# A change to a kernel

A Trainium2 kernel in raw Bass. Each change is traced through the code before it is run; then its result is given, and at the end why.

## The inputs

From the reference program:

~~~python
kernel_name = 'mk_audio_tower_d1_tok_audfeat256_r4_2fc61b'
~~~

The reference program's inputs, by name, type and shape:

~~~text
x: float32 [64, 125, 64]
L0_tok_A_log: float32 [3, 64, 64]
L0_tok_D: float32 [3, 64]
L0_tok_W_dbc: float32 [3, 129, 64]
L0_tok_W_dt: float32 [3, 64, 1]
L0_tok_b_dt: float32 [3, 64]
L0_attn_wqv_w: float32 [1536, 64]
L0_attn_wqv_b: float32 [1536]
L0_attn_wk: float32 [8, 64]
L0_attn_fanin_w: float32 [64, 64]
L0_attn_fanin_b: float32 [64]
L0_ffn_router_w1: float32 [64, 32]
L0_ffn_router_b1: float32 [32]
L0_ffn_router_w2: float32 [32, 6]
L0_ffn_router_b2: float32 [6]
L0_ffn_expert_w1: float32 [6, 64, 64]
L0_ffn_expert_b1: float32 [6, 64]
L0_ffn_expert_w2: float32 [6, 64, 64]
L0_ffn_expert_b2: float32 [6, 64]
L0_ffn_expert_w3: float32 [6, 64, 64]
L0_ffn_expert_b3: float32 [6, 64]
~~~

## The kernel

This version passes the check below. Parts that the changes do not touch are left out, as marked.

~~~python
import concourse.bass as bass
from concourse import mybir
from contextlib import ExitStack
# ... lines 4 to 17 stand in the diff
NHP = 4
NE = 6
TT = 4 * T
EPS = 1e-5
def build(nc, d, out):
    F = mybir.dt.float32
    BF = mybir.dt.bfloat16
# ... lines 25 to 30 left out
    with ctx:
        def sb(name, shape, dt=F, stack=ctx):
            return stack.enter_context(nc.sbuf_tensor(name, shape, dt))
        def sem(name):
            return ctx.enter_context(nc.semaphore(name))
        h_tok = sb("h_tok", [128, HALF])
        mean_w = sb("mean_w", [128, 128])
        ident = sb("ident", [128, 128])
        w_q = sb("w_q", [128, 2, NHP, 128])
# ... lines 40 to 46 stand in the diff
        w_fan = sb("w_fan", [128, 128])
        b_fan = sb("b_fan", [128, 1])
        w_r1 = sb("w_r1", [128, 64])
        b_r1 = sb("b_r1", [64, 1])
        w_r2 = sb("w_r2", [64, 2 * NE])
# ... lines 52 to 54 left out
        b_e1 = sb("b_e1", [128, NE // 2])
        w_e2 = sb("w_e2", [128, NE // 2, 128])
        b_e2 = sb("b_e2", [128, NE // 2])
        w_e3 = sb("w_e3", [128, NE // 2, 128])
# ... lines 59 to 97 stand in the diff
        cent = sb("cent", [128, HALF])
        sq = sb("sq", [128, HALF])
        rstd = sb("rstd", [128, HALF])
        scores = sb("scores", [128, 2, BATCH, 32])
# ... lines 102 to 111 left out
        v_all = sb("v_all", [128, BATCH, 2, 2, D], F, vals)
        sig = sb("sig", [128, 2, 512], F, vals)
        gated = sb("gated", [128, HB, 32], F, vals)
# ... lines 115 to 125 left out
        eo = sb("eo", [TT, 3, NE * D])
        mix = sb("mix", [TT, 16, D])
        fin = sb("fin", [TT, 16, D])
        P = ctx.enter_context(nc.psum_tensor("P", [128, 8, 512], F))
        x_first = sem("x_first")
        x_rest = sem("x_rest")
# ... lines 132 to 134 left out
        delta_bcast = sem("delta_bcast")
        dx_bcast = sem("dx_bcast")
        exp_done = sem("exp_done")
        u_done = sem("u_done")
        scan_done = sem("scan_done")
        prod_done = sem("prod_done")
        reduce_done = sem("reduce_done")
        y_copy = sem("y_copy")
        pooled = sem("pooled")
        split_done = sem("split_done")
        decay_zero = sem("decay_zero")
        proj_done = sem("proj_done")
        proj_evac = sem("proj_evac")
        act_pre = sem("act_pre")
        dve_pre = sem("dve_pre")
# ... lines 150 to 155 stand in the diff
        q_ready = sem("q_ready")
        k_proj = sem("k_proj")
        k_ready = sem("k_ready")
        diff_dve = sem("diff_dve")
# ... lines 160 to 179 left out
        e12_relu = sem("e12_relu")
        e3_done = sem("e3_done")
        e3_used = sem("e3_used")
        mixing = sem("mixing")
# ... lines 184 to 191 stand in the diff
        D_SP0, D_LOST, D_DELTA, D_DX = range(1, 5)
        PER_DVE = 4
        def wait(eng, s, v):
            if isinstance(v, int) and v <= 0:
                return
            eng.wait_ge(s, v)
        def flat(t3, l, c):
            return t3[:, c, :] if l == 0 else t3[:, :, :].rearrange("p (c two) n -> p c (two n)", two=2)[:, c, :]
        def schedule(eng, step):
            for l in range(LAYERS):
                last = CH[l] - 1
                step((l, 0, 0), None if l == 0 else (l - 1, CH[l - 1] - 1, 1), (l, 1, 1))
                if last - 1 > 2:
                    with eng.Fori(0, (last - 1) // 2) as pair:
# ... lines 206 to 208 left out
                elif last > 1:
                    step((l, 1, 1), (l, 0, 0), (l, 2, 0))
                    step((l, 2, 0), (l, 1, 1), (l, 3, 1))
                step((l, last, 1), (l, last - 1, 0), (l + 1, 0, 0) if l + 1 < LAYERS else None)
# ... lines 213 to 217 left out
        def wait_diff(eng, i):
            eng.wait_ge(diff_pool if BY_POOL[i] else diff_dve, made[i])
        def wait_dist(eng, i):
            if i >= 0:
# ... lines 222 to 228 stand in the diff
        block = ctx.enter_context(nc.Block())
        def difference(engine, eng, i, tile):
            hg, t, s, hp = tile
            wait_dist(eng, i - RD)
            q = q_all[:, hp, s * HALF:(s + 1) * HALF].rearrange("p (b t) -> p b t", t=T)
            k = k_all[:, hp, s * HALF:(s + 1) * HALF].rearrange("p (b t) -> p b t", t=T)[:, :, t:t + 1].broadcast_to([128, HB, T])
# ... lines 235 to 241 stand in the diff
            sp.dma_start(a_neg[:], d["a_log"]).then_inc(w_loaded, 16)
            sp.dma_start(sel_red[:], d["sel_red"]).then_inc(w_loaded, 16)
# ... lines 244 to 250 stand in the diff
                k = BASE[l] + c
                wait(sp, dx_bcast, PAIRS * (k - 1))
# ... lines 253 to 265 stand in the diff
        @block.scalar
        def _(act):
            act.wait_ge(const_done, 1)
# ... lines 269 to 315 stand in the diff
            def step(chunk, prev, nxt):
                l, c, slot = chunk
                k = BASE[l] + c
                if isinstance(c, int) and c == 0:
# ... lines 320 to 333 stand in the diff
            act.wait_ge(const_done, 2)
            schedule(act, step)
            finish(LAYERS - 1, CH[-1] - 1, 1)
            act.wait_ge(weights_loaded, 16 * len(LATER))
# ... lines 338 to 347 left out
            for i in range(16):
                hp, s, c = i // 4, i // 2 % 2, i % 2
                act.wait_ge(q_proj, i + 1)
                nc.scalar.activation(q_all[:, hp, s * HALF + c * COLS:s * HALF + (c + 1) * COLS], P[:, 4 + i % 4, 0:COLS], ACT.Identity,
                                     bias=b_q[:, hp:hp + 1]).then_inc(q_ready, 1)
            def exps(hg):
                act.wait_ge(dist_used, len(TILES) // 2 * (hg + 1))
                act.wait_ge(pad_zero, 2)
                for i in range(4):
                    s, c = i // 2, i % 2
                    nc.scalar.activation(scores[:, hg, 32 * s + 16 * c:32 * s + 16 * c + 16, 0:T],
                                         P[:, 4 * hg + i, 0:COLS].rearrange("p (b t) -> p b t", t=T), ACT.Exp, scale=-0.125).then_inc(scores_exp, 1)
            for i in range(len(TILES)):
                if not BY_DVE[i]:
                    wait_diff(act, i)
                    wait(act, dist_used, i - RD + 1)
                    nc.scalar.activation(dist[:, i % RD, :], diff[:, i % RD, :], ACT.Abs).then_inc(dist_act, 1)
# ... lines 365 to 367 left out
            for c in range(2):
                act.wait_ge(o_done, c + 1)
                nc.scalar.activation(sig[:, c, :], P[:, 4 + c, :], ACT.Sigmoid, scale=1.702).then_inc(sig_done, 1)
            norm(1)
            for c in range(2):
                act.wait_ge(r1_done, c + 1)
                nc.scalar.activation(rh[:, c * COLS:(c + 1) * COLS], P[0:64, 4 + c, 0:COLS], ACT.Relu, bias=b_r1[:, 0:1]).then_inc(rh_ready, 1)
            act.wait_ge(route, 3)
            nc.scalar.activation(prob[:], logit[:], ACT.Exp).then_inc(route_exp, 1)
            act.wait_ge(route, 6)
            nc.scalar.activation(gate[:], prob[:], ACT.Exp).then_inc(route_exp, 1)
            for i in range(24):
                layer, pair, s, c = i // 12, i // 4 % 3, i // 2 % 2, i % 2
                act.wait_ge(e12_done, i + 1)
                nc.scalar.activation((h2 if layer else h1)[:, pair, s, c * COLS:(c + 1) * COLS], P[:, i % 4, 0:COLS], ACT.Relu,
                                     bias=(b_e2 if layer else b_e1)[:, pair:pair + 1]).then_inc(e12_relu, 1)
        @block.vector
        def _(dve):
            dve.wait_ge(w_loaded, 128)
            nc.vector.tensor_scalar(out=a_neg[:], in0=a_neg[:], scalar1=80.0, scalar2=None, op0=ALU.min).then_inc(const_done, 1)
            dve.wait_ge(a_exp, 1)
# ... lines 389 to 405 stand in the diff
                prelude(0, 0, 0, part)
            dve.wait_ge(x_rest, 16)
            def finish(l, c, slot):
# ... lines 409 to 447 stand in the diff
            def norm(n, x, dst, after):
                for c in range(2):
                    cols = slice(c * COLS, (c + 1) * COLS)
                    dve.wait_ge(ln["mean"], 2 * n + c + 1)
                    nc.vector.tensor_tensor(out=cent[:, cols], in0=x[:, cols], in1=P[:, c, 0:COLS], op=ALU.subtract).then_inc(ln["cent"], 1)
                for c in range(2):
                    cols = slice(c * COLS, (c + 1) * COLS)
                    dve.wait_ge(ln["var"], 2 * n + c + 1)
                    nc.vector.tensor_scalar(out=rstd[:, cols], in0=P[:, 2 + c, 0:COLS], scalar1=EPS, scalar2=None, op0=ALU.add).then_inc(ln["eps"], 1)
                for c in range(2):
                    cols = slice(c * COLS, (c + 1) * COLS)
                    dve.wait_ge(ln["sd"], 2 * n + c + 1)
                    nc.vector.reciprocal(sq[:, cols], rstd[:, cols]).then_inc(ln["rstd"], 1)
                    dve.wait_ge(ln["rstd"], 2 * n + c + 1)
# ... lines 462 to 468 stand in the diff
            dve.wait_ge(ln["out"], 2)
            nc.vector.tensor_tensor(out=res[:, :].rearrange("p (b t) -> p b t", t=T), in0=h_tok[:, :].rearrange("p (b t) -> p b t", t=T),
                                    in1=normed[:, :, 0:T], op=ALU.add).then_inc(h_ready, 1)
            for hp in range(NHP):
                for i in range(4):
                    dve.wait_ge(k_proj, i + 1)
                    nc.vector.tensor_scalar(out=k_all[:, hp, i * COLS:(i + 1) * COLS], in0=P[:, i, 0:COLS], scalar1=w_k[:, hp:hp + 1], scalar2=None,
                                            op0=ALU.mult).then_inc(k_ready, 1)
            dve.wait_ge(k_ready, 16)
            dve.wait_ge(q_ready, 16)
            def soft(hg):
# ... lines 480 to 483 left out
                nc.vector.tensor_scalar(out=esum[:, hg, :], in0=esum[:, hg, :], scalar1=1.0, scalar2=None, op0=ALU.add).then_inc(softmax, 1)
# ... lines 485 to 487 left out
                nc.vector.tensor_scalar(out=esum[:, hg, :], in0=esum[:, hg, :], scalar1=key_rows[:, 0:1], scalar2=None, op0=ALU.mult).then_inc(softmax, 1)
                dve.wait_ge(softmax, 6 * hg + 4)
                nc.vector.tensor_tensor(out=sc, in0=sc, in1=esum[:, hg, :].unsqueeze(2).broadcast_to([128, BATCH, 32]), op=ALU.mult).then_inc(softmax, 1)
                dve.wait_ge(softmax, 6 * hg + 5)
                nc.vector.transpose(scores_t[:, hg, :, :].rearrange("p b t -> p (b t)"), sc.rearrange("p b t -> p (b t)")).then_inc(softmax, 1)
            def size(i):
                if i >= 0 and BY_DVE[i]:
                    wait_diff(dve, i)
                    wait(dve, dist_used, i - RD + 1)
# ... lines 497 to 506 left out
            for i in range(32):
                dve.wait_ge(v_proj, i + 1)
                nc.vector.tensor_tensor(out=v_all[:, 2 * i:2 * i + 2, :, :, :].rearrange("p b f g w -> p b (f g w)"), in0=P[:, i % 4, :].rearrange("p (b n) -> p b n", b=2),
                                        in1=b_v[:, :].unsqueeze(1).broadcast_to([128, 2, 256]), op=ALU.add).then_inc(v_ready, 1)
            for c in range(2):
                dve.wait_ge(sig_done, c + 1)
                nc.vector.tensor_tensor(out=gated[:, 16 * c:16 * c + 16, :].rearrange("p b t -> p (b t)"), in0=P[:, 4 + c, :], in1=sig[:, c, :], op=ALU.mult).then_inc(gated_done, 1)
            dve.wait_ge(h_ready, 1)
            for c in range(2):
                cols = slice(c * COLS, (c + 1) * COLS)
                dve.wait_ge(fan_done, c + 1)
                nc.vector.scalar_tensor_tensor(out=h_att[:, cols], in0=P[:, 6 + c, 0:COLS], scalar=b_fan[:, 0:1], in1=res[:, cols], op0=ALU.add, op1=ALU.add).then_inc(att_done, 1)
# ... lines 519 to 525 left out
            def per_expert(v):
                return v.unsqueeze(2).broadcast_to([TT, 16, NE])
            dve.wait_ge(r2_done, 1)
            chained(nc.vector.tensor_tensor(out=logit[:], in0=P[0:TT, 7, 0:96].rearrange("p (k e) -> p k e", e=NE),
                                            in1=b_r2[:, :].unsqueeze(1).broadcast_to([TT, 16, NE]), op=ALU.add))
            chained(nc.vector.reduce_max(stat[:, 0, :], logit[:], AX.X))
            chained(nc.vector.tensor_tensor(out=logit[:], in0=logit[:], in1=per_expert(stat[:, 0, :]), op=ALU.subtract))
# ... lines 533 to 535 left out
            chained(nc.vector.tensor_tensor(out=prob[:], in0=prob[:], in1=per_expert(stat[:, 2, :]), op=ALU.mult))
            for n, op in ((0, ALU.is_ge), (1, ALU.is_gt)):
                for e in range(NE):
                    chained(nc.vector.tensor_tensor(out=beats[:, n, :, e * NE:(e + 1) * NE], in0=prob[:], in1=prob[:, :, e:e + 1].broadcast_to([TT, 16, NE]), op=op))
                chained(nc.vector.tensor_tensor(out=beats[:, n, :, :], in0=beats[:, n, :, :], in1=lower[:, n, :, :].rearrange("p a b -> p (a b)").unsqueeze(1).broadcast_to([TT, 16, NE * NE]), op=ALU.mult))
            chained(nc.vector.tensor_tensor(out=beats[:, 0, :, :], in0=beats[:, 0, :, :], in1=beats[:, 1, :, :], op=ALU.add))
# ... lines 542 to 544 left out
            chained(nc.vector.tensor_tensor(out=gate[:], in0=gate[:], in1=rank[:], op=ALU.mult))
            chained(nc.vector.reduce_sum(stat[:, 3, :], gate[:], AX.X))
            chained(nc.vector.reciprocal(stat[:, 0, :], stat[:, 3, :]))
            chained(nc.vector.tensor_tensor(out=gate[:], in0=gate[:], in1=per_expert(stat[:, 0, :]), op=ALU.mult))
            def experts(v):
                return v.rearrange("p (e o) -> p e o", e=NE)
            def weigh(i):
                dve.wait_ge(e3_used, i + 1)
                nc.vector.tensor_tensor(out=experts(eo[:, i % 3, :]), in0=experts(eo[:, i % 3, :]), in1=gate[:, i, :].unsqueeze(2).broadcast_to([TT, NE, D]),
                                        op=ALU.mult).then_inc(mixing, 1)
# ... lines 555 to 557 left out
            for i in range(16):
                dve.wait_ge(e3_done, i + 1)
                wait(dve, mixed, i - 2)
                nc.vector.tensor_tensor(out=eo[:, i % 3, :], in0=P[0:TT, 4 + i % 3, 0:NE * D], in1=b_e3[:], op=ALU.add).then_inc(e3_used, 1)
# ... lines 562 to 570 left out
            for c in range(2):
                for s in range(2):
                    def tiles(t3):
                        return t3[:, 8 * c:8 * c + 8, :].rearrange("p (k s) (j l) -> p s k j l", s=2, j=4)[:, s, :, :, :]
                    last = nc.vector.tensor_tensor(out=tiles(fin), in0=tiles(mix), in1=P[0:TT, c, :].rearrange("p (k j s l) -> p s k j l", k=4, j=4, s=2)[:, s, :, :, :], op=ALU.add)
            last.then_inc(final, 1)
        @block.gpsimd
        def _(pool):
            def step(chunk, prev, nxt):
# ... lines 580 to 592 stand in the diff
            for i, tile in enumerate(TILES):
                if BY_POOL[i]:
                    difference(nc.gpsimd, pool, i, tile).then_inc(diff_pool, 1)
        @block.tensor
        def _(pe):
            pe.wait_ge(w_loaded, 128)
# ... lines 599 to 605 stand in the diff
                            pe.wait_ge(pooled, BASE[l - 1] + 2 * c + 2)
                        wait(pe, act_pre, PER_ACT * k)
                    elif part == 1:
# ... lines 609 to 639 stand in the diff
                l, c, slot = chunk
                k = BASE[l] + c
                pe.wait_ge(parts_loaded, NDMA * (k + 1))
                for q in range(PAIRS):
                    G = PAIRS * k + q
                    el = q // 2
# ... lines 646 to 666 stand in the diff
                    pe.wait_ge(ready, count)
                    nc.tensor.matmul(P[:, c, 0:COLS], mean_w[:], x[:, c * COLS:(c + 1) * COLS], start=True, stop=True).then_inc(ln["mean"], 1)
                for c in range(2):
                    pe.wait_ge(ln["sq"], 2 * n + c + 1)
                    nc.tensor.matmul(P[:, 2 + c, 0:COLS], mean_w[:], sq[:, c * COLS:(c + 1) * COLS], start=True, stop=True).then_inc(ln["var"], 1)
            norm(0, h_tok, y_copy, NCH)
            pe.wait_ge(ln["out"], 2)
            for i in range(4):
                s, c = i // 2, i % 2
                nc.tensor.matmul(P[:, i, 0:COLS], sel_k[:, s, :], normed[:, 16 * c:16 * c + 16, 0:T], start=True, stop=True).then_inc(k_proj, 1)
            for i in range(16):
                hp, s, c = i // 4, i // 2 % 2, i % 2
                wait(pe, q_ready, i - 3)
                nc.tensor.matmul(P[:, 4 + i % 4, 0:COLS], w_q[:, s, hp, :], normed[:, 16 * c:16 * c + 16, 0:T], start=True, stop=True).then_inc(q_proj, 1)
            pe.wait_ge(k_ready, 16)
            for i, (hg, t, s, hp) in enumerate(TILES):
                if i == len(TILES) // 2:
                    pe.wait_ge(q_ready, 16)
                wait_dist(pe, i)
                lo_row = 64 * (hp % 2)
                for c in range(2):
# ... lines 688 to 693 stand in the diff
                wait(pe, v_ready, i - 3)
                for b in (2 * i, 2 * i + 1):
                    for h4 in range(4):
                        last = nc.tensor.matmul(P[32 * h4:32 * h4 + 32, i % 4, 256 * (b % 2):256 * (b % 2) + 256], normed[:, b % HB, :], w_v[:, b // HB, h4, :],
                                                start=True, stop=True, tile_position=(0, 32 * h4))
                last.then_inc(v_proj, 1)
# ... lines 700 to 702 left out
            for b32 in range(HB):
                for s in range(2):
                    b = s * HB + b32
                    for n, (f, hg) in enumerate(((0, 0), (0, 1), (1, 0), (1, 1))):
                        last = nc.tensor.matmul(P[64 * s:64 * s + 64, 4 + b32 // 16, 32 * (b32 % 16):32 * (b32 % 16) + 32], v_all[:, b, f, hg, :],
                                                (scores if f else scores_t)[:, hg, b, :], start=(n == 0), stop=(n == 3), tile_position=(0, 64 * s))
                if b32 % 16 == 15:
                    last.then_inc(o_done, 1)
# ... lines 711 to 718 left out
            for k in range(8):
                last = nc.tensor.matmul(P[0:TT, 7, 2 * NE * k:2 * NE * (k + 1)], rh[:, TT * k:TT * (k + 1)], w_r2[:], start=True, stop=True)
            last.then_inc(r2_done, 1)
            for i in range(24):
                layer, pair, s, c = i // 12, i // 4 % 3, i // 2 % 2, i % 2
                cols = slice(c * COLS, (c + 1) * COLS)
                wait(pe, e12_relu, max(i - 3, i - 11 if layer else 0))
# ... lines 726 to 728 left out
            for i in range(16):
                k, s = i // 2, i % 2
                wait(pe, e3_used, i - 2)
                for pair in range(NE // 2):
                    last = nc.tensor.matmul(P[0:TT, 4 + i % 3, 128 * pair:128 * pair + 128], h2[:, pair, s, TT * k:TT * (k + 1)], w_e3[:, pair, :], start=True, stop=True)
                last.then_inc(e3_done, 1)
            for k in range(8):
                nc.tensor.transpose(P[0:TT, k // 4, 128 * (k % 4):128 * (k % 4) + 128], h_att[:, TT * k:TT * (k + 1)], ident[:]).then_inc(back, 1)
def lay_out(i):
    f = np.float32
    e = np.arange(D)
    def chan(a):
        a = np.asarray(a)
# ... lines 742 to 749 stand in the diff
        for s in range(2):
            rows = half_of == s
            for part, block in ((0, wd[1:65]), (1, wd[65:129])):
                w[rows, l, part, 64 * s:64 * s + 64] = chan(block.T)[rows]
            w[np.ix_(rows, [l], [2], rows)] = chan(wd[0])[rows][:, None, None, None]
    o["w_ssm"] = w
    v = np.zeros((128, LAYERS, 2), f)
    o["skip_w"] = np.zeros((128, LAYERS, 128), f)
    for l in range(LAYERS):
        v[:, l, 0] = chan(i["L0_tok_W_dt"][l][:, 0])
        v[:, l, 1] = chan(i["L0_tok_b_dt"][l])
        o["skip_w"][np.arange(128), l, np.arange(128)] = chan(i["L0_tok_D"][l])
    o["vecs"] = v
    al = np.asarray(i["L0_tok_A_log"]).transpose(2, 0, 1)
    o["a_log"] = np.concatenate([al, al], axis=0)
    wq = np.asarray(i["L0_attn_wqv_w"]).reshape(3, 4, 2, D, D)
    o["w_q"] = np.zeros((128, 2, NHP, 128), f)
    o["w_v"] = np.zeros((128, 2, 4, 2, 2, D), f)
    wv = np.asarray(i["L0_attn_wqv_w"]).reshape(3, 2, 4, D, D)[1:]
    o["w_e1"] = np.zeros((128, 2, NE // 2, 128), f)
    o["w_r1"] = np.zeros((128, 2, 32), f)
    o["w_fan"] = np.zeros((2, D, 128), f)
    for s in range(2):
        rows = half_of == s
        o["w_q"][rows, s] = chan(wq[0].transpose(3, 0, 1, 2).reshape(D, NHP, 128))[rows]
        o["w_v"][rows, s] = chan(wv.transpose(4, 2, 0, 1, 3))[rows]
        o["w_e1"][rows, s] = chan(np.asarray(i["L0_ffn_expert_w1"]).transpose(1, 0, 2).reshape(D, NE // 2, 128))[rows]
        o["w_r1"][rows, s] = chan(i["L0_ffn_router_w1"])[rows]
        o["w_fan"][s][:, rows] = chan(i["L0_attn_fanin_w"])[rows].T
    o["w_v"] = o["w_v"].reshape(128, 2, 4, 256)
    o["w_r1"] = o["w_r1"].reshape(128, 64)
    o["w_fan"] = o["w_fan"].reshape(128, 128)
    bq = np.asarray(i["L0_attn_wqv_b"]).reshape(3, 4, 128)
    o["b_q"] = bq[0].T
    o["w_k"] = np.asarray(i["L0_attn_wk"]).reshape(4, 128).T
    bv = np.asarray(i["L0_attn_wqv_b"]).reshape(3, 2, 4, 1, D)[1:].transpose(2, 3, 0, 1, 4)
    o["b_v"] = np.broadcast_to(bv, (4, 32, 2, 2, D)).reshape(128, 256)
    o["b_fan"] = chan(i["L0_attn_fanin_b"])[:, None]
    o["b_r1"] = np.tile(np.asarray(i["L0_ffn_router_b1"]), 2)[:, None]
# ... lines 789 to 791 left out
    o["w_r2"] = o["w_r2"].reshape(64, 2 * NE)
    o["b_r2"] = np.broadcast_to(np.asarray(i["L0_ffn_router_b2"]), (TT, NE))
    for n in (2, 3):
        w = np.zeros((2, D, NE // 2, 2, D), f)
        for e in range(NE):
            w[e % 2, :, e // 2, e % 2] = i[f"L0_ffn_expert_w{n}"][e]
        o[f"w_e{n}"] = w.reshape(128, NE // 2, 128)
    for n in (1, 2):
        o[f"b_e{n}"] = np.asarray(i[f"L0_ffn_expert_b{n}"]).reshape(NE // 2, 128).T
    o["b_e3"] = np.broadcast_to(np.asarray(i["L0_ffn_expert_b3"]).reshape(1, NE * D), (TT, NE * D))
    return o
def constants():
# ... lines 804 to 806 left out
    for h in range(2):
        for el in range(16):
            s[h, :, el, h, el] = 1.0
    o["sel_red"] = s.reshape(128, 16, 32)
    o["neg_id"] = -np.eye(128, dtype=f).astype(np.dtype("bfloat16"))
    b = np.zeros((3, 2, 16, 16, 2, 64), f)
    for h in range(2):
        for el in range(16):
            b[:, h, el, el, h, :] = 1.0
    o["sel_bc"] = b.reshape(96, 16, 128).astype(np.dtype("bfloat16"))
    half_of = np.repeat(np.tile(np.arange(2), 4), 16)
    chan_of = (np.arange(4)[:, None, None] * 16 + np.zeros((1, 2, 1), int) + np.arange(16)).reshape(128)
    o["mean_w"] = ((half_of[:, None] == half_of[None, :]) / D).astype(f)
    o["ident"] = np.eye(128, dtype=f)
    o["sel_k"] = np.stack([((half_of == s)[:, None] & (chan_of[:, None] == np.tile(np.arange(D), 2)[None, :])) for s in range(2)], axis=1).astype(f)
    k = np.zeros((2, D, T, 2, 32), f)
# ... lines 823 to 825 left out
    o["sel_key"] = k.reshape(128, T, 64)
    o["key_rows"] = (np.arange(128) % 32 < T).astype(f)[:, None]
    own, other = np.meshgrid(np.arange(NE), np.arange(NE), indexing="ij")
    o["lower"] = np.broadcast_to(np.stack([other < own, other > own]).astype(f), (TT, 2, NE, NE))
    return o
def kernel(**inputs):
# ... lines 832 to 835 left out
    arrays = {k: np.ascontiguousarray(v) for k, v in {**lay_out(inputs), **constants()}.items()}
    d = {k: nc.dram_tensor("in_" + k, a.shape, _mybir.dt.from_np(a.dtype), kind="ExternalInput").ap() for k, a in arrays.items()}
    out = nc.dram_tensor("out", (TT, 16, D), _mybir.dt.float32, kind="ExternalOutput").ap()
    build(nc, d, out)
    r = _run(nc, [{"in_" + k: a for k, a in arrays.items()}], core_ids=[0])
    o = r.results[0]["out"].reshape(4, T, 8, 2, D)
    return np.ascontiguousarray(o.transpose(3, 2, 0, 1, 4).reshape(BATCH, T, D))
~~~

## The check

Each version is built for the chip and then run in the instruction-level simulator with its race detector on. The run must end, and the outputs must be finite and agree with the reference within bounds. A version can fail by a data race, a semaphore race, a deadlock, NaN or inf, wrong values, a read of memory that it has not written, or a refusal by the build. The simulator fills memory that was never written with NaN and refuses most reads of bytes that still belong to an earlier tile. The race detector takes semaphore waits and drains, with what follows from them, as order. Queue order serves between TensorE's matmuls and transposes, except in the row-tile case below; on another engine it does not order a compute instruction's write after an earlier compute instruction's read, whatever the distance. It also counts as data races, when nothing orders them, two engines on one PSUM bank and 32-partition quadrant, reads included; two matmuls from different row tiles of one tiling mode into one bank and quadrant; and two Pool instructions in which different Q7 cores both read or both write the same 16 partitions, the cores being counted from each operand's start partition. A wait on an engine's compute instruction covers its earlier compute instructions. Most reads of SBUF or PSUM bytes last written under another tensor's name are refused, padding included.

## Change 1, to the kernel above

~~~diff
--- before.py
+++ after.py
@@ -4,14 +4,15 @@
 import numpy as np
 BATCH, SEQ, D, NS, LAYERS = 64, 125, 64, 64, 3
 HB = BATCH // 2
-LEN = [SEQ, SEQ // 2, SEQ // 4]
+LEN = [SEQ // 4 * 4, SEQ // 4 * 2, SEQ // 4]
 CB = [4, 8, 16]
-W = [CB[l] * LEN[l] for l in range(LAYERS)]
+W = CB[0] * LEN[0]
+assert all(CB[l] * LEN[l] == W for l in range(LAYERS)) and SEQ // 2 // 2 == SEQ // 4
 CH = [HB // CB[l] for l in range(LAYERS)]
 BASE = [0, CH[0], CH[0] + CH[1]]
 NCH = sum(CH)
 PAIRS = D // 2
-WMAX = 512
+QUADS = D // 4
 T = LEN[2]
 HALF = HB * T
 COLS = HALF // 2
@@ -40,7 +41,6 @@
         b_q = sb("b_q", [128, NHP])
         w_k = sb("w_k", [128, NHP])
         sel_k = sb("sel_k", [128, 2, 128])
-        w_v = sb("w_v", [128, 2, 4, 256])
         b_v = sb("b_v", [128, 256])
         sel_key = sb("sel_key", [128, T, 64])
         key_rows = sb("key_rows", [128, 1])
@@ -59,39 +59,40 @@
         b_e3 = sb("b_e3", [TT, NE * D])
         def sb1(name, shape, dt=F):
             return sb(name, shape, dt, ssm)
-        x_l = [sb1("x_l0", [128, CH[0], W[0]]), sb1("x_l1", [128, 2 * CH[1], W[1] // 2]), sb1("x_l2", [128, 2 * CH[2], W[2] // 2])]
+        x_l = [sb1("x_l0", [128, CH[0], W]), sb1("x_l1", [128, 2 * CH[1], W // 2]), sb1("x_l2", [128, 2 * CH[2], W // 2])]
         w_ssm = sb1("w_ssm", [128, LAYERS, 3, 128])
         vecs = sb1("vecs", [128, LAYERS, 2])
         a_neg = sb1("a_neg", [128, LAYERS, D])
         sel_red = sb1("sel_red", [128, 16, 32])
         sel_bc = sb1("sel_bc", [96, 16, 128], BF)
-        parts = sb1("parts", [96, 2, 4, 2, W[0]], BF)
-        bmat = sb1("bmat", [128, 2, W[0]])
-        cmat = sb1("cmat", [128, 2, W[0]])
-        z = sb1("z", [128, W[0]])
-        az = sb1("az", [128, W[0]])
-        ez = sb1("ez", [128, W[0]])
-        lnz = sb1("lnz", [128, W[0]])
-        onepe = sb1("onepe", [128, W[0]])
-        lost = sb1("lost", [128, W[0]])
+        parts = sb1("parts", [96, 2, 4, 2, W], BF)
+        bmat = sb1("bmat", [128, 2, W])
+        cmat = sb1("cmat", [128, 2, W])
+        z = sb1("z", [128, W])
+        ez = sb1("ez", [128, W])
+        az = ez
+        lnz = sb1("lnz", [128, W])
+        onepe = sb1("onepe", [128, W])
+        lost = onepe
         skip_w = sb1("skip_w", [128, LAYERS, 128])
         neg_id = sb1("neg_id", [128, 128], BF)
-        sp0 = sb1("sp0", [128, W[0]])
-        src = sb1("src", [128, 2, W[0]])
-        hi = sb1("hi", [128, 2, W[0]], BF)
-        mid = sb1("mid", [128, 2, W[0]], BF)
-        lo = sb1("lo", [128, 2, W[0]], BF)
-        RA, RU, RH, RG = 4, 4, 4, 4
-        decay = sb1("decay", [128, RA, 2 * W[0]])
-        u = sb1("u", [128, RU, 2 * W[0]])
-        h = sb1("h", [128, RH, 2 * W[0]])
-        g = sb1("g", [128, RG, 2 * W[0]])
-        y_sb = sb1("y_sb", [128, W[0]])
+        sp0 = sb1("sp0", [128, W])
+        src = sb1("src", [128, 2, W])
+        hi = sb1("hi", [128, 2, W], BF)
+        mid = sb1("mid", [128, 2, W], BF)
+        lo = sb1("lo", [128, 2, W], BF)
+        RA, RU, RH, RG = 2, 2, 4, 4
+        decay = sb1("decay", [128, RA, 4 * W])
+        u = sb1("u", [128, RU, 4 * W])
+        h = sb1("h", [128, RH, 4 * W])
+        g = sb1("g", [128, RG, 4 * W])
+        y_sb = sb1("y_sb", [128, W])
         ps_delta = ssm.enter_context(nc.psum_tensor("ps_delta", [128, 2, 512], F))
         ps_dx = ssm.enter_context(nc.psum_tensor("ps_dx", [128, 2, 2, 512], F))
         ps_y = ssm.enter_context(nc.psum_tensor("ps_y", [128, 512], F))
         ps_proj = ssm.enter_context(nc.psum_tensor("ps_proj", [128, 512], F))
         ssm.close()
+        w_v = sb("w_v", [128, 2, 4, 256])
         normed = sb("normed", [128, HB, 32])
         h_att = sb("h_att", [128, HALF])
         res = sb("res", [128, HALF])
@@ -150,6 +151,7 @@
         parts_loaded = sem("parts_loaded")
         stored = sem("stored")
         weights_loaded = sem("weights_loaded")
+        w_v_loaded = sem("w_v_loaded")
         h_ready = sem("h_ready")
         ln = {n: sem("ln_" + n) for n in ("mean", "cent", "sq", "var", "eps", "sd", "rstd", "out")}
         q_proj = sem("q_proj")
@@ -184,8 +186,8 @@
         mixed = sem("mixed")
         back = sem("back")
         final = sem("final")
-        LAG = 7
-        PRE = 9
+        LAG = 4
+        PRE = 10
         NDMA = 12 * 16
         A_Z, A_AZ, A_EZ, A_ONEPE, A_LNZ, A_HI, A_MID0, A_LO0, A_MID1, A_LO1 = range(1, 11)
         PER_ACT = 10
@@ -222,7 +224,7 @@
                 eng.wait_ge(dist_dve if BY_DVE[i] else dist_act, sized[i])
         def batches(t3, s):
             return t3[:, :, :] if s is None else t3[:, 16 * s:16 * s + 16, 0:T]
-        LATER = [(mean_w, "mean_w"), (w_q, "w_q"), (b_q, "b_q"), (w_k, "w_k"), (sel_k, "sel_k"), (w_v, "w_v"),
+        LATER = [(mean_w, "mean_w"), (w_q, "w_q"), (b_q, "b_q"), (w_k, "w_k"), (sel_k, "sel_k"),
                  (b_v, "b_v"), (sel_key, "sel_key"), (key_rows, "key_rows"), (w_fan, "w_fan"), (b_fan, "b_fan"), (w_r1, "w_r1"),
                  (b_r1, "b_r1"), (w_r2, "w_r2"), (b_r2, "b_r2"), (lower, "lower"), (w_e1, "w_e1"), (b_e1, "b_e1"), (w_e2, "w_e2"),
                  (b_e2, "b_e2"), (w_e3, "w_e3"), (b_e3, "b_e3")]
@@ -235,7 +237,7 @@
             return engine.tensor_tensor(out=diff[:, i % RD, :].rearrange("p (b t) -> p b t", t=T), in0=q, in1=k, op=ALU.subtract)
         @block.sync
         def _(sp):
-            sp.dma_start(x_l[0][:, 0, :], d["x"][:, 0:W[0]]).then_inc(x_first, 16)
+            sp.dma_start(x_l[0][:, 0, :], d["x"][:, 0:W]).then_inc(x_first, 16)
             sp.dma_start(w_ssm[:], d["w_ssm"]).then_inc(w_loaded, 16)
             sp.dma_start(vecs[:], d["vecs"]).then_inc(w_loaded, 16)
             sp.dma_start(sel_bc[:], d["sel_bc"]).then_inc(w_loaded, 16)
@@ -244,7 +246,7 @@
             sp.dma_start(skip_w[:], d["skip_w"]).then_inc(w_loaded, 16)
             sp.dma_start(neg_id[:], d["neg_id"]).then_inc(w_loaded, 16)
             sp.dma_start(ident[:], d["ident"]).then_inc(w_loaded, 16)
-            sp.dma_start(x_l[0][:, 1:CH[0], :], d["x"][:, W[0]:].rearrange("p (c n) -> p c n", n=W[0])).then_inc(x_rest, 16)
+            sp.dma_start(x_l[0][:, 1:CH[0], :], d["x"][:, W:].rearrange("p (c n) -> p c n", n=W)).then_inc(x_rest, 16)
             for tile, name in LATER:
                 sp.dma_start(tile[:], d[name]).then_inc(weights_loaded, 16)
             def load_parts(l, c, slot):
@@ -253,13 +255,15 @@
                 for i, (piece, n) in enumerate(((hi, A_HI), (mid, A_MID1), (lo, A_LO1))):
                     sp.wait_ge(act_pre, PER_ACT * k + n)
                     for j in range(4):
-                        sp.dma_start(parts[32 * i:32 * i + 32, slot, j, :, 0:W[l]], piece[32 * j:32 * j + 32, :, 0:W[l]])\
+                        sp.dma_start(parts[32 * i:32 * i + 32, slot, j, :, 0:W], piece[32 * j:32 * j + 32, :, 0:W])\
                           .then_inc(parts_loaded, 16)
             load_parts(0, 0, 0)
             def step(chunk, prev, nxt):
                 if nxt:
                     load_parts(*nxt)
             schedule(sp, step)
+            sp.wait_ge(y_copy, NCH)
+            sp.dma_start(w_v[:], d["w_v"]).then_inc(w_v_loaded, 16)
             sp.wait_ge(final, 1)
             sp.dma_start(out, fin[:]).then_inc(stored, 16)
             sp.wait_ge(stored, 16)
@@ -269,47 +273,45 @@
             nc.scalar.activation(a_neg[:], a_neg[:], ACT.Exp).then_inc(a_exp, 1)
             def prelude(l, c, slot, part):
                 k = BASE[l] + c
-                n = W[l]
                 def done(n):
                     act.wait_ge(act_pre, PER_ACT * k + n)
                 if part == 0:
                     wait(act, dve_pre, PER_DVE * k)
                     act.wait_ge(proj_done, 3 * k + 1)
-                    nc.scalar.activation(z[:, 0:n], ps_proj[:, 0:n], ACT.Identity, bias=vecs[:, l, 1:2], scale=vecs[:, l, 0:1]).then_inc(act_pre, 1)
+                    nc.scalar.activation(z[:, 0:W], ps_proj[:, 0:W], ACT.Identity, bias=vecs[:, l, 1:2], scale=vecs[:, l, 0:1]).then_inc(act_pre, 1)
                     done(A_Z)
-                    nc.scalar.activation(az[:, 0:n], z[:, 0:n], ACT.Abs).then_inc(act_pre, 1)
+                    nc.scalar.activation(az[:, 0:W], z[:, 0:W], ACT.Abs).then_inc(act_pre, 1)
                 elif part == 1:
                     wait(act, u_done, PAIRS * (k - 1))
                     act.wait_ge(proj_done, 3 * k + 2)
-                    nc.scalar.activation(bmat[:, slot, 0:n], ps_proj[:, 0:n], ACT.Copy).then_inc(proj_evac, 1)
+                    nc.scalar.activation(bmat[:, slot, :], ps_proj[:, 0:W], ACT.Copy).then_inc(proj_evac, 1)
                     done(A_AZ)
-                    nc.scalar.activation(ez[:, 0:n], az[:, 0:n], ACT.Exp, scale=-1.0).then_inc(act_pre, 1)
+                    nc.scalar.activation(ez[:, 0:W], az[:, 0:W], ACT.Exp, scale=-1.0).then_inc(act_pre, 1)
                 elif part == 2:
-                    wait(act, prod_done, PAIRS * (k - 1))
+                    wait(act, prod_done, QUADS * (k - 1))
                     act.wait_ge(proj_done, 3 * k + 3)
-                    nc.scalar.activation(cmat[:, slot, 0:n], ps_proj[:, 0:n], ACT.Copy).then_inc(proj_evac, 1)
+                    nc.scalar.activation(cmat[:, slot, :], ps_proj[:, 0:W], ACT.Copy).then_inc(proj_evac, 1)
                     done(A_EZ)
-                    nc.scalar.activation(onepe[:, 0:n], ez[:, 0:n], ACT.Identity, bias=1.0).then_inc(act_pre, 1)
+                    nc.scalar.activation(onepe[:, 0:W], ez[:, 0:W], ACT.Identity, bias=1.0).then_inc(act_pre, 1)
                 elif part == 3:
-                    nc.scalar.activation(lnz[:, 0:n], ez[:, 0:n], ACT.Ln, bias=1.0).then_inc(act_pre, 1)
+                    nc.scalar.activation(lnz[:, 0:W], ez[:, 0:W], ACT.Ln, bias=1.0).then_inc(act_pre, 1)
                 elif part == 4:
                     wait(act, parts_loaded, NDMA * k)
                     act.wait_ge(dve_pre, PER_DVE * k + D_DX)
-                    nc.scalar.activation(hi[:, :, 0:n], src[:, :, 0:n], ACT.Copy).then_inc(act_pre, 1)
+                    nc.scalar.activation(hi[:, :, 0:W], src[:, :, 0:W], ACT.Copy).then_inc(act_pre, 1)
                 else:
                     which, third = (part - 5) // 2, (part - 5) % 2
                     act.wait_ge(split_done, 4 * k + part - 4)
-                    nc.scalar.activation((lo if third else mid)[:, which, 0:n], ps_proj[:, 0:n], ACT.Copy).then_inc(act_pre, 1)
+                    nc.scalar.activation((lo if third else mid)[:, which, 0:W], ps_proj[:, 0:W], ACT.Copy).then_inc(act_pre, 1)
             def finish(l, c, slot):
                 k = BASE[l] + c
-                n = W[l]
-                act.wait_ge(reduce_done, PAIRS * (k + 1))
+                act.wait_ge(reduce_done, QUADS * (k + 1))
                 if l < 2:
                     if not (isinstance(k, int) and k == 0):
                         act.wait_ge(pooled, k)
-                    nc.scalar.activation(y_sb[:, 0:n], ps_y[:, 0:n], ACT.Copy, scale=0.5).then_inc(y_copy, 1)
+                    nc.scalar.activation(y_sb[:, 0:W], ps_y[:, 0:W], ACT.Copy, scale=0.5).then_inc(y_copy, 1)
                 else:
-                    nc.scalar.activation(h_tok[:, c * n:(c + 1) * n], ps_y[:, 0:n], ACT.Copy).then_inc(y_copy, 1)
+                    nc.scalar.activation(h_tok[:, c * W:(c + 1) * W], ps_y[:, 0:W], ACT.Copy).then_inc(y_copy, 1)
             AT = {PRE + 1: 0, PRE + 2: 1, PRE + 3: 2, PRE + 4: 3, PRE + 8: 4, PRE + 10: 5, PRE + 12: 6, PRE + 14: 7, PRE + 16: 8}
             for part in range(9):
                 prelude(0, 0, 0, part)
@@ -320,14 +322,16 @@
                     act.wait_ge(decay_zero, l + 1)
                 for q in range(PAIRS):
                     G = PAIRS * k + q
-                    wait(act, scan_done, G - RA + 1)
+                    m = q // 2
+                    if q % 2 == 0:
+                        wait(act, scan_done, QUADS * k + m - RA + 1)
                     for r in range(2):
-                        e = 16 * ((2 * q + r) % 4) + q // 2
+                        j = (2 * q + r) % 4
                         act.wait_ge(delta_bcast, 2 * G + r + 1)
-                        dst = decay[:, q % RA, r * W[l]:(r + 1) * W[l]].rearrange("p (b t) -> p b t", t=LEN[l])
-                        s = ps_delta[:, r, 0:W[l]].rearrange("p (b t) -> p b t", t=LEN[l])
-                        nc.scalar.activation(dst[:, :, 1:], s[:, :, 1:], ACT.Exp, scale=a_neg[:, l, e:e + 1]).then_inc(exp_done, 1)
-                    if prev and q == LAG:
+                        dst = decay[:, m % RA, j * W:(j + 1) * W].rearrange("p (b t) -> p b t", t=LEN[l])
+                        s = ps_delta[:, r, 0:W].rearrange("p (b t) -> p b t", t=LEN[l])
+                        nc.scalar.activation(dst[:, :, 1:], s[:, :, 1:], ACT.Exp, scale=a_neg[:, l, 16 * j + m:16 * j + m + 1]).then_inc(exp_done, 1)
+                    if prev and q == 2 * LAG:
                         finish(*prev)
                     if nxt and q in AT:
                         prelude(*nxt, AT[q])
@@ -389,17 +393,16 @@
             nc.vector.tensor_scalar(out=a_neg[:], in0=a_neg[:], scalar1=-1.0, scalar2=None, op0=ALU.mult).then_inc(const_done, 1)
             def prelude(l, c, slot, part):
                 k = BASE[l] + c
-                n = W[l]
                 if part == 0:
                     dve.wait_ge(act_pre, PER_ACT * k + A_LNZ)
-                    nc.vector.scalar_tensor_tensor(out=sp0[:, 0:n], in0=z[:, 0:n], scalar=0.0, in1=lnz[:, 0:n], op0=ALU.max, op1=ALU.add).then_inc(dve_pre, 1)
-                    nc.vector.scalar_tensor_tensor(out=lost[:, 0:n], in0=onepe[:, 0:n], scalar=1.0, in1=ez[:, 0:n], op0=ALU.subtract, op1=ALU.subtract).then_inc(dve_pre, 1)
+                    nc.vector.scalar_tensor_tensor(out=sp0[:, 0:W], in0=z[:, 0:W], scalar=0.0, in1=lnz[:, 0:W], op0=ALU.max, op1=ALU.add).then_inc(dve_pre, 1)
+                    nc.vector.scalar_tensor_tensor(out=lost[:, 0:W], in0=onepe[:, 0:W], scalar=1.0, in1=ez[:, 0:W], op0=ALU.subtract, op1=ALU.subtract).then_inc(dve_pre, 1)
                 elif part == 1:
                     dve.wait_ge(dve_pre, PER_DVE * k + D_LOST)
-                    nc.vector.tensor_tensor(out=src[:, 0, 0:n], in0=sp0[:, 0:n], in1=lost[:, 0:n], op=ALU.subtract).then_inc(dve_pre, 1)
+                    nc.vector.tensor_tensor(out=src[:, 0, 0:W], in0=sp0[:, 0:W], in1=lost[:, 0:W], op=ALU.subtract).then_inc(dve_pre, 1)
                 else:
                     dve.wait_ge(dve_pre, PER_DVE * k + D_DELTA)
-                    nc.vector.tensor_tensor(out=src[:, 1, 0:n], in0=src[:, 0, 0:n], in1=flat(x_l[l], l, c), op=ALU.mult).then_inc(dve_pre, 1)
+                    nc.vector.tensor_tensor(out=src[:, 1, 0:W], in0=src[:, 0, 0:W], in1=flat(x_l[l], l, c), op=ALU.mult).then_inc(dve_pre, 1)
             AT = {PRE + 5: 0, PRE + 6: 1, PRE + 7: 2}
             dve.wait_ge(x_first, 16)
             for part in range(3):
@@ -409,39 +412,46 @@
                 if l < 2:
                     k = BASE[l] + c
                     dve.wait_ge(y_copy, k + 1)
-                    pairs = y_sb[:, 0:W[l]].rearrange("p (b t) -> p b t", t=LEN[l])[:, :, 0:2 * LEN[l + 1]].rearrange("p b (t two) -> p b t two", two=2)
+                    pairs = y_sb[:, 0:W].rearrange("p (b t) -> p b t", t=LEN[l])[:, :, 0:2 * LEN[l + 1]].rearrange("p b (t two) -> p b t two", two=2)
                     dst = x_l[l + 1][:, c, :].rearrange("p (b t) -> p b t", t=LEN[l + 1])
                     nc.vector.tensor_tensor(out=dst, in0=pairs[:, :, :, 0], in1=pairs[:, :, :, 1], op=ALU.add).then_inc(pooled, 1)
             def inputs(l, k, slot, q):
                 G = PAIRS * k + q
+                m = q // 2
                 dve.wait_ge(dx_bcast, G + 1)
-                wait(dve, scan_done, G - RU + 1)
-                nc.vector.tensor_tensor(out=u[:, q % RU, 0:2 * W[l]].rearrange("p (r n) -> p r n", r=2), in0=ps_dx[:, q % 2, :, 0:W[l]],
-                                        in1=bmat[:, slot, 0:W[l]].unsqueeze(1).broadcast_to([128, 2, W[l]]), op=ALU.mult).then_inc(u_done, 1)
+                if q % 2 == 0:
+                    wait(dve, scan_done, QUADS * k + m - RU + 1)
+                dst = u[:, m % RU, 2 * (q % 2) * W:2 * (q % 2 + 1) * W].rearrange("p (r n) -> p r n", r=2)
+                nc.vector.tensor_tensor(out=dst, in0=ps_dx[:, q % 2, :, 0:W], in1=bmat[:, slot, :].unsqueeze(1).broadcast_to([128, 2, W]), op=ALU.mult)\
+                  .then_inc(u_done, 1)
             def step(chunk, prev, nxt):
                 l, c, slot = chunk
                 k = BASE[l] + c
                 if isinstance(c, int) and c == 0:
-                    wait(dve, scan_done, PAIRS * k)
+                    wait(dve, scan_done, QUADS * k)
                     for a in range(RA):
-                        dst = decay[:, a, 0:2 * W[l]].rearrange("p (b t) -> p b t", t=LEN[l])[:, :, 0:1]
+                        dst = decay[:, a, :].rearrange("p (b t) -> p b t", t=LEN[l])[:, :, 0:1]
                         last = nc.vector.memset(dst, 0.0)
                     last.then_inc(decay_zero, 1)
                 dve.wait_ge(proj_evac, 2 * k + 1)
                 inputs(l, k, slot, 0)
-                for q in range(PAIRS):
-                    G = PAIRS * k + q
-                    if q + 1 < PAIRS:
-                        inputs(l, k, slot, q + 1)
-                    dve.wait_ge(u_done, G + 1)
-                    dve.wait_ge(exp_done, 2 * G + 2)
-                    wait(dve, prod_done, G - RH + 1)
-                    nc.vector.tensor_tensor_scan(out=h[:, q % RH, 0:2 * W[l]], data0=decay[:, q % RA, 0:2 * W[l]], data1=u[:, q % RU, 0:2 * W[l]],
+                inputs(l, k, slot, 1)
+                for m in range(QUADS):
+                    M = QUADS * k + m
+                    if prev and m == LAG:
+                        finish(*prev)
+                    if m + 1 < QUADS:
+                        inputs(l, k, slot, 2 * m + 2)
+                    for q in (2 * m, 2 * m + 1):
+                        if nxt and q in AT:
+                            prelude(*nxt, AT[q])
+                    if m + 1 < QUADS:
+                        inputs(l, k, slot, 2 * m + 3)
+                    dve.wait_ge(u_done, 2 * M + 2)
+                    dve.wait_ge(exp_done, 4 * M + 4)
+                    wait(dve, prod_done, M - RH + 1)
+                    nc.vector.tensor_tensor_scan(out=h[:, m % RH, :], data0=decay[:, m % RA, :], data1=u[:, m % RU, :],
                                                  initial=0.0, op0=ALU.mult, op1=ALU.add).then_inc(scan_done, 1)
-                    if prev and q == LAG + 1:
-                        finish(*prev)
-                    if nxt and q in AT:
-                        prelude(*nxt, AT[q])
             dve.wait_ge(const_done, 2)
             schedule(dve, step)
             dve.wait_ge(weights_loaded, 16 * len(LATER))
@@ -462,7 +472,7 @@
                     nc.vector.tensor_tensor(out=dst(c), in0=cent[:, cols].rearrange("p (b t) -> p b t", t=T),
                                             in1=sq[:, cols].rearrange("p (b t) -> p b t", t=T), op=ALU.mult).then_inc(ln["out"], 1)
             dve.wait_ge(y_copy, NCH)
-            dve.wait_ge(reduce_done, PAIRS * NCH)
+            dve.wait_ge(reduce_done, QUADS * NCH)
             nc.vector.memset(normed[:, :, T:32], 0.0).then_inc(pad_zero, 1)
             nc.vector.memset(scores[:, :, :, T:32], 0.0).then_inc(pad_zero, 1)
             norm(0, h_tok, lambda c: normed[:, 16 * c:16 * c + 16, 0:T], 0)
@@ -580,13 +590,12 @@
                 l, c, slot = chunk
                 k = BASE[l] + c
                 pool.wait_ge(proj_evac, 2 * k + 2)
-                for q in range(PAIRS):
-                    G = PAIRS * k + q
-                    pool.wait_ge(scan_done, G + 1)
-                    wait(pool, reduce_done, G - RG + 1)
-                    nc.gpsimd.tensor_tensor(out=g[:, q % RG, 0:2 * W[l]].rearrange("p (r n) -> p r n", r=2),
-                                            in0=h[:, q % RH, 0:2 * W[l]].rearrange("p (r n) -> p r n", r=2),
-                                            in1=cmat[:, slot, 0:W[l]].unsqueeze(1).broadcast_to([128, 2, W[l]]), op=ALU.mult).then_inc(prod_done, 1)
+                for m in range(QUADS):
+                    M = QUADS * k + m
+                    pool.wait_ge(scan_done, M + 1)
+                    wait(pool, reduce_done, M - RG + 1)
+                    nc.gpsimd.tensor_tensor(out=g[:, m % RG, :].rearrange("p (r n) -> p r n", r=4), in0=h[:, m % RH, :].rearrange("p (r n) -> p r n", r=4),
+                                            in1=cmat[:, slot, :].unsqueeze(1).broadcast_to([128, 4, W]), op=ALU.mult).then_inc(prod_done, 1)
             schedule(pool, step)
             pool.wait_ge(k_ready, 16)
             pool.wait_ge(q_ready, 16)
@@ -599,7 +608,6 @@
             pe.wait_ge(x_first, 16)
             def project(l, c, slot, part):
                 k = BASE[l] + c
-                n = W[l]
                 if part < 3:
                     if part == 0:
                         if l > 0:
@@ -609,31 +617,28 @@
                         pe.wait_ge(act_pre, PER_ACT * k + A_Z)
                     else:
                         pe.wait_ge(proj_evac, 2 * k + 1)
-                    nc.tensor.matmul(ps_proj[:, 0:n], w_ssm[:, l, (2, 0, 1)[part], :], flat(x_l[l], l, c), start=True, stop=True).then_inc(proj_done, 1)
+                    nc.tensor.matmul(ps_proj[:, 0:W], w_ssm[:, l, (2, 0, 1)[part], :], flat(x_l[l], l, c), start=True, stop=True).then_inc(proj_done, 1)
                 else:
                     which, third = (part - 3) // 2, (part - 3) % 2
                     if third:
                         pe.wait_ge(act_pre, PER_ACT * k + (A_MID1 if which else A_MID0))
-                        nc.tensor.matmul(ps_proj[:, 0:n], neg_id[:], mid[:, which, 0:n], start=False, stop=True, skip_group_check=True).then_inc(split_done, 1)
+                        nc.tensor.matmul(ps_proj[:, 0:W], neg_id[:], mid[:, which, 0:W], start=False, stop=True, skip_group_check=True).then_inc(split_done, 1)
                     else:
                         pe.wait_ge(act_pre, PER_ACT * k + (A_LO0 if which else A_HI))
                         pe.wait_ge(proj_evac, 2 * k + 2)
-                        nc.tensor.matmul(ps_proj[:, 0:n], ident[:], src[:, which, 0:n], start=True, stop=False)
-                        nc.tensor.matmul(ps_proj[:, 0:n], neg_id[:], hi[:, which, 0:n], start=False, stop=True).then_inc(split_done, 1)
+                        nc.tensor.matmul(ps_proj[:, 0:W], ident[:], src[:, which, 0:W], start=True, stop=False)
+                        nc.tensor.matmul(ps_proj[:, 0:W], neg_id[:], hi[:, which, 0:W], start=False, stop=True).then_inc(split_done, 1)
             for part in range(7):
                 project(0, 0, 0, part)
             pe.wait_ge(x_rest, 16)
-            def reduce(l, c, slot, q):
-                G = PAIRS * (BASE[l] + c) + q
-                pe.wait_ge(prod_done, G + 1)
-                if q == 0:
+            def reduce(l, c, slot, m):
+                pe.wait_ge(prod_done, QUADS * (BASE[l] + c) + m + 1)
+                if m == 0:
                     wait(pe, y_copy, BASE[l] + c)
-                    nc.tensor.matmul(ps_y[:, 0:W[l]], skip_w[:, l, :], flat(x_l[l], l, c), start=True, stop=False, skip_group_check=True)
-                for r in range(2):
-                    j = (2 * q + r) % 4
-                    el = q // 2
-                    last = nc.tensor.matmul(ps_y[32 * j:32 * j + 32, 0:W[l]], sel_red[:, el, :], g[:, q % RG, r * W[l]:(r + 1) * W[l]],
-                                            start=False, stop=(el == 15), tile_position=(0, 32 * j), skip_group_check=True)
+                    nc.tensor.matmul(ps_y[:, 0:W], skip_w[:, l, :], flat(x_l[l], l, c), start=True, stop=False, skip_group_check=True)
+                for j in range(4):
+                    last = nc.tensor.matmul(ps_y[32 * j:32 * j + 32, 0:W], sel_red[:, m, :], g[:, m % RG, j * W:(j + 1) * W],
+                                            start=False, stop=(m == QUADS - 1), tile_position=(0, 32 * j), skip_group_check=True)
                 last.then_inc(reduce_done, 1)
             AT = {PRE: 0, PRE + 1: 1, PRE + 2: 2, PRE + 9: 3, PRE + 11: 4, PRE + 13: 5, PRE + 15: 6}
             def step(chunk, prev, nxt):
@@ -646,21 +651,23 @@
                     for r in range(2):
                         j = (2 * q + r) % 4
                         wait(pe, exp_done, 2 * G + r - 1)
-                        nc.tensor.matmul(ps_delta[:, r, 0:W[l]], sel_bc[:, el, :], parts[:, slot, j, 0, 0:W[l]], start=True, stop=True).then_inc(delta_bcast, 1)
+                        nc.tensor.matmul(ps_delta[:, r, 0:W], sel_bc[:, el, :], parts[:, slot, j, 0, 0:W], start=True, stop=True).then_inc(delta_bcast, 1)
                     wait(pe, u_done, G - 1)
                     for r in range(2):
                         j = (2 * q + r) % 4
-                        last = nc.tensor.matmul(ps_dx[:, q % 2, r, 0:W[l]], sel_bc[:, el, :], parts[:, slot, j, 1, 0:W[l]], start=True, stop=True)
+                        last = nc.tensor.matmul(ps_dx[:, q % 2, r, 0:W], sel_bc[:, el, :], parts[:, slot, j, 1, 0:W], start=True, stop=True)
                     last.then_inc(dx_bcast, 1)
-                    if q >= LAG:
-                        reduce(l, c, slot, q - LAG)
-                    elif prev:
-                        reduce(*prev, PAIRS - LAG + q)
+                    if q % 2:
+                        m = q // 2
+                        if m >= LAG:
+                            reduce(l, c, slot, m - LAG)
+                        elif prev:
+                            reduce(*prev, QUADS - LAG + m)
                     if nxt and q in AT:
                         project(*nxt, AT[q])
             schedule(pe, step)
-            for q in range(PAIRS - LAG, PAIRS):
-                reduce(LAYERS - 1, CH[-1] - 1, 1, q)
+            for m in range(QUADS - LAG, QUADS):
+                reduce(LAYERS - 1, CH[-1] - 1, 1, m)
             pe.wait_ge(weights_loaded, 16 * len(LATER))
             def norm(n, x, ready, count):
                 for c in range(2):
@@ -688,6 +695,7 @@
                     last = nc.tensor.matmul(P[lo_row:lo_row + 64, 4 * hg + 2 * s + c, 0:COLS], sel_key[:, t, :], dist[:, i % RD, c * COLS:(c + 1) * COLS],
                                             start=(t == 0), stop=(t == T - 1), tile_position=(0, lo_row))
                 last.then_inc(dist_used, 1)
+            pe.wait_ge(w_v_loaded, 16)
             pe.wait_ge(pad_zero, 1)
             pe.wait_ge(scores_exp, 4)
             for i in range(32):
@@ -742,8 +750,8 @@
         return np.repeat(a.reshape(4, 1, 16, *a.shape[1:]), 2, axis=1).reshape(128, *a.shape[1:])
     half_of = np.repeat(np.tile(np.arange(2), 4), 16)
     o = {}
-    x = np.asarray(i["x"]).reshape(2, HB, SEQ, 4, 16)
-    o["x"] = np.ascontiguousarray(x.transpose(3, 0, 4, 1, 2).reshape(128, HB * SEQ))
+    x = np.asarray(i["x"]).reshape(2, HB, SEQ, 4, 16)[:, :, :LEN[0]]
+    o["x"] = np.ascontiguousarray(x.transpose(3, 0, 4, 1, 2).reshape(128, HB * LEN[0]))
     w = np.zeros((128, LAYERS, 3, 128), f)
     for l in range(LAYERS):
         wd = np.asarray(i["L0_tok_W_dbc"][l])
~~~

### Trace

1. The hunks, in order.
- Constants: `LEN` becomes [124, 62, 31], `W` = 496 for every layer (992 B as bf16, 1984 B as fp32), `QUADS` = 16.
- `w_v` leaves the early allocations and is allocated after `ssm.close()`. It leaves `LATER` and gets its own semaphore `w_v_loaded`.
- SSM tensors are resized to `W`. `az` aliases `ez`, `lost` aliases `onepe`. `RA, RU` = 2, `RH, RG` = 4. `decay`, `u`, `h`, `g` grow to rows of `4 * W`.
- `LAG` = 4 (now counted in quads), `PRE` = 10.
- Sync: the x loads use `W`; the `w_v` DMA is issued after `y_copy >= NCH`.
- Act, DVE, Pool, PE: `scan_done`, `prod_done` and `reduce_done` count quads; the DVE loop runs over `m`; the reduce does four matmuls per quad.
- Host: x is cut to 124 steps.

2. SBUF space, SSM stack, bytes per partition after the change.
- `x_l`: 8·496·4 = 15872; 8·248·4 = 7936; 4·248·4 = 3968. Sum 27776.
- `w_ssm` 4608, `vecs` 24, `a_neg` 768, `sel_red` 2048, `sel_bc` 4096: 11544.
- `parts` 16·496·2 = 15872. `bmat` and `cmat` 7936.
- `z`, `ez`, `lnz`, `onepe`, `sp0`: 5·1984 = 9920. `skip_w` 1536, `neg_id` 256, `src` 3968, `hi`/`mid`/`lo` 5952, `y_sb` 1984.
- The four rings: one slot is 4·496·4 = 7936, and there are 2+2+4+4 = 12 slots: 95232.
- SSM total: 27776 + 11544 + 15872 + 7936 + 9920 + 13696 + 95232 = 181976.

3. SBUF space, persistent tensors that are live beside that stack (`HALF` = 32·31 = 992).
- `h_tok` 3968, `mean_w` 512, `ident` 512, `w_q` 4096, `b_q` 16, `w_k` 16, `sel_k` 1024, `b_v` 1024, `sel_key` 31·64·4 = 7936, `key_rows` 4.
- `w_fan` 512, `b_fan` 4, `w_r1` 256, `b_r1` 4, `w_r2` 48, `b_e1` 12, `w_e2` 1536, `b_e2` 12, `w_e3` 1536, `b_e3` 1536.
- These add to 24564.
- Lines 52 to 54 are left out. `lay_out` and `constants` give the shapes of the three names in `LATER` that have no printed declaration: `b_r2` 24, `lower` 2·36·4 = 288, `w_e1` 2·3·128·4 = 3072. Sum 3384.
- Persistent total 27948. Grand total 181976 + 27948 = 209924 before any alignment.
- The Trainium skill, "SBUF — State Buffer", gives 224 KiB active less 16 KiB of descriptor scratch, about 208 KiB = 212992. The margin is about 2,900 bytes. About 45 tensors padded to 32 bytes add well under 1.5 KiB. It fits.
- After `ssm.close()` the 8192 bytes of `w_v` only move, so that phase needs no more than before.

4. The moved `w_v`. It now lies on the first 8192 bytes of the freed stack, which `x_l0` held (15872 bytes). Are all readers of `x_l0` done before the DMA? The readers are the PE `project` and `reduce` of layer 0 and the DVE `src[:, 1]` product. `CH` = [8, 4, 2], `NCH` = 14. `sp.wait_ge(y_copy, NCH)` follows act's last `finish`, which waits `reduce_done >= 16·14` = 224. That count follows Pool and DVE's last scan, so it covers their earlier instructions. PE reads `w_v` after `pe.wait_ge(w_v_loaded, 16)`. Within the freed stack, `normed` and later tensors shift by 8192 bytes; DVE first writes `normed` after the same `y_copy` wait, and the first writes of the later tensors, by whatever engine, come behind that wait. The `16 * len(LATER)` waits shrink with the list.

5. Alias `az = ez`. `Abs` of chunk k+1 writes the bytes that DVE's `lost` op of chunk k read. Part 0 opens with `wait(act, dve_pre, PER_DVE * k)`, which covers all four DVE ops. Act's own `Ln` read of chunk k precedes `A_Z`, and `done(A_Z)` covers it. The in-place `Exp` follows `done(A_AZ)`.
Alias `lost = onepe`. DVE writes in place after `act_pre >= A_LNZ` (5), past `A_ONEPE` (4). `Ln` reads `ez`, not `onepe`. The next `onepe` write in part 2 lies behind the same `dve_pre` wait, which includes `D_DELTA`, the reader of `lost`.

6. Ring counts, k = 0 and beyond.
- `decay`: q = 4 is m = 2, slot 0, wait `scan_done >= 1`, the scan of m = 0. q = 5 writes the same slot behind that wait. At k = 1, q = 0 waits 15, the scan of M = 14, slot 0. At q = 31 slot 1 waited 14 at q = 30, the scan of m = 13.
- `u`: in iteration m, `inputs(2m+2)` waits `scan_done >= M`, the scan of M−1, last reader of slot (m+1)%2. At a chunk start q = 0 waits 16k−1, slot 0 last read by M = 16k−2.
- The scan waits `u_done >= 2M+2` and `exp_done >= 4M+4`: M = 0 gives 2 and 4; M = 223 gives 448 and 896, the totals 32·14 and 64·14.
- `h`: `prod_done >= M−3`. `g`: `reduce_done >= M−3`. Both name the reader four quads back.
- `decay` memset: `scan_done >= 16k`, and 1984 divides by 124, 62 and 31. It overwrites columns that act wrote in the earlier layer; those writes precede the scans waited on.
- `cmat`: `prod_done >= 16(k−1)` covers chunk k−2, the earlier owner of the slot.

7. Layout. Segment j = (2q+r)%4 of `decay` takes q even for j = 0, 1 and q odd for j = 2, 3. `u` puts q odd at offset `2*W`, the same order. The scale index `16*j + m` equals the old `e`. `sel_red[:, m, :]` and partitions `32*j` match. `h_tok` receives 2·496 = 992 columns.

8. Is the cut of step 124 safe? The old `pairs` line took only `0:2 * LEN[l + 1]` = 124 steps, and the scan runs forward, so step 124 never reached an output.

9. Can the queues lock? Positions within a chunk:
- Pool M needs reduce M−4. PE issues reduce(m−4) at q = 2m+1, after `dx_bcast` for that q. It needs prod M−4, from scan M−4, which DVE issues in iteration m−4 after inputs up to 2m−5. Those are earlier.
- Scan M needs prod M−4, which needs reduce M−8, issued at PE q = 2m−7.
- The last reduce of `prev` is at PE q = 7. Act's `finish` is at q = 8, after `delta_bcast` of q = 8. PE's reduce(0) at q = 9 waits `y_copy`; satisfied. `finish` waits `pooled >= k`, issued a chunk earlier.
- DVE's `finish` at m = 4 needs act's exps of q = 8, which wait `scan_done >= 16k+3`; scans 0 to 3 are issued. PE q = 8 needs `u_done >= G−1` only after its delta matmuls, and inputs 8 and 9 were issued at m = 3.
- PE q = 10 `project` part 0 waits `pooled`, which DVE gives at m = 4 before `inputs(10)`.
- DVE prelude q = 15 runs at m = 7 after `inputs(16)` and needs act q = 14. Act's q = 14 needs scan 5. Parts 1 and 2 run at m = 8, after `inputs(18)`. Act part 4 sits after its exps of q = 18, which need scan 7, and waits `D_DX`. `inputs(18)` needs PE q = 18's dx, which needs `exp_done >= 2G` (act q = 17) and `u_done` for q = 16. All precede. PE q = 19 needs exps of q = 18, issued before part 4, and its `project` waits `A_HI` after `dx_bcast`, so `inputs(19)` proceeds.
- Act q = 20, 22, 24, 26 follow PE q = 19, 21, 23, 25. No cycle forms.

10. Operands. The scan runs 1984 fp32 elements from SBUF, all starting at partition 0. Matmul outputs are 496 columns, within a bank. The Trainium skill does not say what free size limits a scan or a Pool op.

11. Forecast. No race, lock or wrong index was found. The nearest risk is SBUF space, 209924 of about 212992 bytes. The riskiest new access is the `w_v` DMA over `x_l0`, closed by `sp.wait_ge(y_copy, NCH)`. The version should pass.

Verdict before the run: it passes the check (chance of passing: 77 in 100).

### Result

The version passed the check.

## Why change 1 passed

A near version deadlocked:

~~~text
DeadlockException: Deadlock detected!
simulate(): machine quiescent with 7 timeline(s) still parked — deadlock:
  Core 0: PE waits for DVE, DVE waits for PE.
  The program has branches, so an instruction said to be still to come may never run.
  Core 0: PE is stuck at I-10263 (EventSemaphore, just before kernel.py:620): pooled (Sem113) is 11 and must be >= 12. DVE I-5218 (TensorTensor, kernel.py:417) would add 1, but comes 5 instructions after I-5209, where DVE is stuck.
[cut]
~~~

From that version to this one:

~~~diff
--- before.py
+++ after.py
@@ -188,5 +188,5 @@
         final = sem("final")
         LAG = 4
-        PRE = 9
+        PRE = 10
         NDMA = 12 * 16
         A_Z, A_AZ, A_EZ, A_ONEPE, A_LNZ, A_HI, A_MID0, A_LO0, A_MID1, A_LO1 = range(1, 11)
@@ -439,4 +439,6 @@
                 for m in range(QUADS):
                     M = QUADS * k + m
+                    if prev and m == LAG:
+                        finish(*prev)
                     if m + 1 < QUADS:
                         inputs(l, k, slot, 2 * m + 2)
@@ -451,6 +453,4 @@
                     nc.vector.tensor_tensor_scan(out=h[:, m % RH, :], data0=decay[:, m % RA, :], data1=u[:, m % RU, :],
                                                  initial=0.0, op0=ALU.mult, op1=ALU.add).then_inc(scan_done, 1)
-                    if prev and m == LAG:
-                        finish(*prev)
             dve.wait_ge(const_done, 2)
             schedule(dve, step)
~~~

The tightest place is the layer boundary, where PE waits on DVE's pooling. `project` part 0 holds `pe.wait_ge(pooled, BASE[l - 1] + 2 * c + 2)` and is issued after PE's q = `PRE`. For layer 2, chunk 1, that is 8 + 2 + 2 = 12, the value in the message ("pooled (Sem113) is 11 and must be >= 12"). The twelfth increment is DVE's `finish(*prev)` for k = 11, issued during chunk k = 12.

In the near version `PRE = 9` and `finish(*prev)` came after the scan of `m == LAG`. PE stopped after q = 9. DVE, in iteration m = 4, first ran `inputs(l, k, slot, 2 * m + 2)` with q = 10, whose `dve.wait_ge(dx_bcast, G + 1)` needs PE's q = 10. That is likely I-5209, where DVE is stuck ahead of I-5218, the `pooled` add.

The rule comes from the code: an increment PE waits for must precede any DVE wait on later PE work. Here `finish(*prev)` opens iteration m = 4, after inputs 8 and 9, and needs only act's `y_copy` at `q == 2 * LAG`. By the code, `PRE = 10` alone would still lock on `inputs` for q = 11 (not run). These are semaphore waits, so such a cycle would hang a chip too (not run).

The trace in hindsight. The forecast was right. Step 9 decided it: PE's `project` part 0 at q = 10 waits on `pooled`, which DVE gives at m = 4 before `inputs(10)`. That is the cycle the near version closed, though step 11 ranked space and the `w_v` DMA higher. Step 3 rested on left-out declarations, taking three shapes from `lay_out` and `constants`, and guessed the padding; step 4 assumed that the moved `w_v` lands on the bytes of `x_l0`, which nothing printed shows. The pass settles the SBUF fit and the 1984-element scan and Pool operands for the build and simulator, not for the chip.

To carry over. When a raw Bass software pipeline is regrouped so that one engine runs further ahead, list for each cross-engine wait what the incrementing engine waits for before its increment, and run it at the layer-boundary chunks where the wait first becomes tight.
